# A change to a kernel

A Trainium2 kernel in Tile for eight cores. Each change is traced through the code before it is run; then its result is given, and at the end why.

## The inputs

From the reference program:

~~~python
kernel_name = 'mk_seq_preln_d1_jaxref_r8_b6d8a0'
~~~

The reference program's inputs, by name, type and shape, before any split over the cores:

~~~text
L0_attn_x: bfloat16 [16, 512, 128]
L0_attn_wq: bfloat16 [128, 128]
L0_attn_wk: bfloat16 [128, 128]
L0_attn_wv: bfloat16 [128, 128]
L0_attn_wo: bfloat16 [128, 128]
L0_ffn_wqkv: bfloat16 [2, 128, 1536]
L0_ffn_q_scale: bfloat16 [2, 64]
L0_ffn_k_scale: bfloat16 [2, 64]
L0_ffn_wo: bfloat16 [2, 512, 128]
L0_ffn_ln_g: bfloat16 [2, 128]
L0_ffn_ln_b: bfloat16 [2, 128]
L0_ffn_w1: bfloat16 [2, 128, 682]
L0_ffn_b1: bfloat16 [2, 682]
L0_ffn_w2: bfloat16 [2, 341, 128]
L0_ffn_b2: bfloat16 [2, 128]
~~~

## The kernel

This version passes the check below. Lines that stand in the diff are not repeated here, as marked.

~~~python
# ... lines 1 to 13 stand in the diff
    return {"L0_attn_x": (("core_a", "core_b", "hbm"), None, None)}
def _tables():
    bf = ml_dtypes.bfloat16
# ... lines 17 to 27 stand in the diff
        for p, kind in enumerate(parts):
            for d in range(8):
                tab[:, p, d] = cos[d] if kind == "A" else sin[d]
                for g in range(4):
                    for j in range(4):
                        base = (4 * g + j) * 8
                        if kind == "A":
                            perm[base + d, g, j, p, d] = 1.0
                        elif d % 2 == 0:
                            perm[base + d + 1, g, j, p, d] = -1.0
# ... lines 38 to 44 stand in the diff
    base = (half + 0.4 * 64) / (1.4 * 64)
    scale = base[None, :] ** ((pos - S // 2) / 32.0)[:, None]
# ... lines 47 to 73 stand in the diff
    out = outs[0]
# ... lines 75 to 131 stand in the diff
            nc.tensor.matmul(pt[:], lhsT=w1a[:, i, :], rhs=C["perm" + n], start=True, stop=True)
            wT[n] = cp.tile([P, 512], BF, name="wT" + n)
            nc.vector.tensor_copy(wT[n][:], pt[:])
        wvo = cp.tile([P, 2, D], BF, name="wvo")
        pt = pm((P, 2, D))
# ... lines 137 to 229 stand in the diff
            r = rows
            for i, o in enumerate((0, 128, 256, 384)):
                nc.tensor.matmul(pc[:, i:i + 1], lhsT=r[:, l, o:o + P], rhs=one[:], start=True, stop=True)
            col = cp.tile([P, 16], F32, name=f"col{l}")
# ... lines 234 to 240 stand in the diff
                    cs = part * HID + a
                    nc.tensor.matmul(pc[0:n, ci:ci + 1], lhsT=r[:, l, 512 + cs:512 + cs + n], rhs=one[:], start=True, stop=False)
                    nc.tensor.matmul(pc[0:n, ci:ci + 1], lhsT=w1r[:, l, cs:cs + n], rhs=lb[:], start=False, stop=True)
                    nc.vector.tensor_copy(col[0:n, ci:ci + 1], pc[0:n, ci:ci + 1])
# ... lines 245 to 403 stand in the diff
                              in_=every[:, r, :].rearrange("p (c d) -> p c d", d=D))
~~~

## The check

Each version is built for the chip and then run in the instruction-level simulator with its race detector on. The run must end, and the outputs must be finite and agree with the reference within bounds. A version can fail by a data race, a semaphore race, a deadlock, NaN or inf, wrong values, a read of memory that it has not written, or a refusal by the build. The simulator fills memory that was never written with NaN and refuses most reads of bytes that still belong to an earlier tile. Tile gives a tile its slot at its first write; tiles of one tag take their slots in the order in which the code first writes them, while other ready work may be reordered; a deadlock over slots is found when the kernel is built. The race detector takes semaphore waits and drains, with what follows from them, as order. Queue order serves between TensorE's matmuls and transposes, except in the row-tile case below; on another engine it does not order a compute instruction's write after an earlier compute instruction's read, whatever the distance. It also counts as data races, when nothing orders them, two engines on one PSUM bank and 32-partition quadrant, reads included; two matmuls from different row tiles of one tiling mode into one bank and quadrant; and two Pool instructions in which different Q7 cores both read or both write the same 16 partitions, the cores being counted from each operand's start partition. A wait on an engine's compute instruction covers its earlier compute instructions. Most reads of SBUF or PSUM bytes last written under another tensor's name are refused, padding included.

## Change 1, to the kernel above

~~~diff
--- before.py
+++ after.py
@@ -1,13 +1,15 @@
 import math
+from contextlib import ExitStack
 import numpy as np
 import ml_dtypes
 import concourse.tile as tile
 from concourse import bass, mybir
 BF = mybir.dt.bfloat16
 F32 = mybir.dt.float32
+I32 = mybir.dt.int32
 ACTF = mybir.ActivationFunctionType
 ALU = mybir.AluOpType
-NB, S, D = 2, 512, 128
+NB, S, D, HS = 2, 512, 128, 256
 HID = 341
 RG = [list(range(8))]
 def input_shard_spec():
@@ -17,11 +19,17 @@
     c = {}
     c["ident"] = np.eye(128)
     c["cmat"] = np.eye(128) - 1.0 / 128
+    c["inv128"] = np.full((128, 1), 1.0 / 128)
+    sel = np.zeros((128, 2))
+    sel[:64, 0] = 1
+    sel[64:, 1] = 1
+    c["sel"] = sel
     pos = np.arange(S)
     fr = 1.0 / 10000.0 ** (np.arange(0, 8, 2) / 8.0)
     ang = np.repeat(pos[:, None] * fr[None, :], 2, axis=-1)
     cos, sin = np.cos(ang).T, np.sin(ang).T
     kinds = {"q": "ABAB", "k": "AABB"}
+    tabs = {}
     for nm, parts in kinds.items():
         perm = np.zeros((128, 4, 4, 4, 8))
         tab = np.zeros((4, 4, 8, S))
@@ -38,7 +46,8 @@
                         else:
                             perm[base + d - 1, g, j, p, d] = 1.0
         c["perm" + nm] = perm.reshape(128, 512)
-        c["tab" + nm] = tab.reshape(128, S)
+        tabs[nm] = tab.reshape(128, S)
+    c["tabq"], c["tabk"] = tabs["q"], tabs["k"]
     half = np.arange(0, 64, 2)
     inv = 1.0 / 10000.0 ** (half / 64.0)
     f = pos[:, None] * inv[None, :]
@@ -47,27 +56,19 @@
     def dup(a):
         a = np.concatenate([a, a], axis=1).T
         return np.concatenate([a, a], axis=0)
-    c["cq"], c["sq"] = dup(np.cos(f) * scale), dup(np.sin(f) * scale)
-    c["ck"], c["sk"] = dup(np.cos(f) / scale), dup(np.sin(f) / scale)
     rot = np.zeros((128, 128))
     for h in range(2):
         for d in range(32):
             rot[h * 64 + d + 32, h * 64 + d] = -1.0
             rot[h * 64 + d, h * 64 + d + 32] = 1.0
     c["rot"] = rot
-    ssel = np.zeros((128, 8, 128))
     esel = np.zeros((128, 8, 128))
     for i in range(8):
         for h in range(2):
-            ssel[64 * h:64 * h + 64, i, 2 * i + h] = 1
             esel[2 * i + h, i, 64 * h:64 * h + 64] = 1
-    c["ssel"], c["esel"] = ssel.reshape(128, -1), esel.reshape(128, -1)
-    r = np.arange(64)
-    m = np.zeros((128, 64))
-    m[:64] = r[:, None] >= r[None, :]
-    m[64:] = r[:, None] <= r[None, :]
-    c["mask"] = m
-    c["inv128"] = np.full((128, 1), 1.0 / 128)
+    c["esel"] = esel.reshape(128, -1)
+    c["cq"], c["ck"] = dup(np.cos(f) * scale), dup(np.cos(f) / scale)
+    c["sq"], c["sk"] = dup(np.sin(f) * scale), dup(np.sin(f) / scale)
     return {k: np.ascontiguousarray(v.astype(np.float32).astype(bf)) for k, v in c.items()}
 def kernel(tc, ins, outs):
     nc = tc.nc
@@ -75,57 +76,88 @@
     P = 128
     tabs = _tables()
     names = list(tabs)
-    widths = [tabs[n].shape[1] for n in names]
+    off = {}
+    o = 0
+    for n in names:
+        off[n] = o
+        o += tabs[n].shape[1]
     packed = np.concatenate([tabs[n] for n in names], axis=1)
     cst_d = nc.inline_tensor(packed, name="cst_pack")
-    from contextlib import ExitStack
     with ExitStack() as es:
         cp = es.enter_context(tc.sbuf_pool(name="consts", bufs=1))
         wk = es.enter_context(tc.sbuf_pool(name="work", bufs=2))
+        wbs = [es.enter_context(tc.sbuf_pool(name=f"wk{b}", bufs=1)) for b in range(NB)]
         ps_s = es.enter_context(tc.psum_pool(name="ps_s", bufs=2))
         ps_m = es.enter_context(tc.psum_pool(name="ps_m", bufs=3))
         ps_a = es.enter_context(tc.psum_pool(name="ps_a", bufs=1))
         def pm(shape=(P, 512), dt=F32):
             return ps_m.tile(list(shape), dt, name="pm", tag="pm")
-        x_sb = cp.tile([P, NB * 4, D], BF, name="x_sb")
-        xin = ins["L0_attn_x"].rearrange("b (t p) d -> p (b t) d", p=P)
-        for b in range(NB):
-            nc.sync.dma_start(out=x_sb[:, 4 * b:4 * b + 4, :], in_=xin[:, 4 * b:4 * b + 4, :])
+        def psc(shape=(P, 2, 512)):
+            return ps_s.tile(list(shape), F32, name="sc", tag="sc")
+        x_sb = cp.tile([P, NB, 4, D], BF, name="x_sb")
+        xin = ins["L0_attn_x"].rearrange("b (t p) d -> p b t d", p=P)
         cst = cp.tile([P, packed.shape[1]], BF, name="cst")
-        C = {}
-        o = 0
-        for n, w in zip(names, widths):
-            C[n] = cst[:, o:o + w]
-            o += w
-        n1 = sum(widths[:2])
-        n2 = n1 + sum(widths[2:6])
-        for a, e in ((0, n1), (n1, n2), (n2, packed.shape[1])):
-            nc.scalar.dma_start(out=cst[:, a:e], in_=cst_d[:, a:e])
+        C = {n: cst[:, off[n]:off[n] + tabs[n].shape[1]] for n in names}
+        def cload(eng, a, e):
+            eng.dma_start(out=cst[:, a:e], in_=cst_d[:, a:e])
         w1a = cp.tile([P, 4, D], BF, name="w1a")
-        for i, n in enumerate(("wq", "wk", "wv", "wo")):
+        nc.sync.dma_start(out=x_sb[:, 0], in_=xin[:, 0])
+        cload(nc.scalar, 0, off["permq"])
+        for i, n in enumerate(("wq", "wk")):
             nc.sync.dma_start(out=w1a[:, i, :], in_=ins["L0_attn_" + n][:, :])
-        wqkv = cp.tile([P, 2, 1536], BF, name="wqkv")
-        nc.gpsimd.dma_start(out=wqkv[:], in_=ins["L0_ffn_wqkv"].rearrange("l d n -> d l n"))
-        wo2 = cp.tile([P, 2, 4, D], BF, name="wo2")
-        nc.gpsimd.dma_start(out=wo2[:].rearrange("p l g n -> p (l g) n"), in_=ins["L0_ffn_wo"].rearrange("l (g p) n -> p (l g) n", p=P))
-        w1r = cp.tile([P, 2, 2 * HID], BF, name="w1r")
-        nc.gpsimd.dma_start(out=w1r[:], in_=ins["L0_ffn_w1"].rearrange("l d n -> d l n"))
-        w2 = cp.tile([P, 2, 3, D], BF, name="w2")
-        nc.gpsimd.memset(w2[:, :, 2, :], 0.0)
-        for l in range(2):
-            nc.sync.dma_start(out=w2[:, l, 0:2, :], in_=ins["L0_ffn_w2"][l, 0:256, :].rearrange("(g p) n -> p g n", p=P))
-        nc.sync.dma_start(out=w2[0:85, :, 2, :], in_=ins["L0_ffn_w2"][:, 256:341, :].rearrange("l p n -> p l n"))
-        nc.sync.dma_start(out=w2[96:97, :, 2, :], in_=ins["L0_ffn_b2"][:, :].unsqueeze(0))
+        cload(nc.scalar, off["permq"], off["tabq"])
+        for i, n in enumerate(("wv", "wo")):
+            nc.sync.dma_start(out=w1a[:, 2 + i, :], in_=ins["L0_attn_" + n][:, :])
+        cload(nc.scalar, off["tabq"], off["rot"])
+        nc.sync.dma_start(out=x_sb[:, 1], in_=xin[:, 1])
         rows = cp.tile([1, 2, 512 + 2 * HID], BF, name="rows")
         for i, n in enumerate(("q_scale", "q_scale", "k_scale", "k_scale")):
             nc.sync.dma_start(out=rows[:, :, 64 * i:64 * i + 64], in_=ins["L0_ffn_" + n][:, :].unsqueeze(0))
         nc.sync.dma_start(out=rows[:, :, 256:384], in_=ins["L0_ffn_ln_g"][:, :].unsqueeze(0))
         nc.sync.dma_start(out=rows[:, :, 384:512], in_=ins["L0_ffn_ln_b"][:, :].unsqueeze(0))
         nc.sync.dma_start(out=rows[:, :, 512:], in_=ins["L0_ffn_b1"][:, :].unsqueeze(0))
+        wqkv = cp.tile([P, 2, 1536], BF, name="wqkv")
+        w1r = cp.tile([P, 2, 2 * HID], BF, name="w1r")
+        wo2 = cp.tile([P, 2, 4, D], BF, name="wo2")
+        w2 = cp.tile([P, 2, 3, D], BF, name="w2")
+        nc.sync.dma_start(out=wqkv[:, 0], in_=ins["L0_ffn_wqkv"][0])
+        cload(nc.sync, off["rot"], off["cq"])
+        cload(nc.sync, off["cq"], packed.shape[1])
+        nc.sync.dma_start(out=wo2[:].rearrange("p l g n -> p (l g) n"), in_=ins["L0_ffn_wo"].rearrange("l (g p) n -> p (l g) n", p=P))
+        nc.sync.dma_start(out=w1r[:], in_=ins["L0_ffn_w1"].rearrange("l d n -> d l n"))
+        nc.gpsimd.memset(w2[:, :, 2, :], 0.0)
+        for l in range(2):
+            nc.sync.dma_start(out=w2[:, l, 0:2, :], in_=ins["L0_ffn_w2"][l, 0:256, :].rearrange("(g p) n -> p g n", p=P))
+        nc.sync.dma_start(out=w2[0:85, :, 2, :], in_=ins["L0_ffn_w2"][:, 256:341, :].rearrange("l p n -> p l n"))
+        nc.sync.dma_start(out=w2[96:97, :, 2, :], in_=ins["L0_ffn_b2"][:, :].unsqueeze(0))
+        nc.sync.dma_start(out=wqkv[:, 1], in_=ins["L0_ffn_wqkv"][1])
         one = cp.tile([1, 1], BF, name="one")
         nc.vector.memset(one[:], 1.0)
-        eps = cp.tile([P, 1], F32, name="eps")
-        nc.vector.memset(eps[:], 1e-5)
+        mhalf = cp.tile([P, 4], F32, name="mhalf")
+        nc.vector.memset(mhalf[:], -0.5)
+        x1T = [cp.tile([P, NB, HS], F32, name=f"x1T{h}") for h in range(2)]
+        xfT = [cp.tile([P, NB, HS], F32, name=f"xfT{h}") for h in range(2)]
+        fin = cp.tile([P, NB, 4, D], BF, name="fin")
+        kTs, vos, ves, rnTs = {}, {}, {}, {}
+        for b in range(NB):
+            rnTs[b] = cp.tile([P, HS], BF, name=f"rnT{b}")
+            nc.gpsimd.memset(rnTs[b][:], 0.0)
+            for l in range(2):
+                kTs[b, l] = cp.tile([P, 4, 64 + S], BF, name=f"kT{b}{l}")
+                nc.gpsimd.memset(kTs[b, l][:, :, 0:64], 0.0)
+                vos[b, l] = cp.tile([P, 4, 8, 65], BF, name=f"vo{b}{l}")
+                nc.gpsimd.memset(vos[b, l][:, :, :, 64:65], 1.0)
+                ves[b, l] = cp.tile([P, 4, 8, 65], BF, name=f"ve{b}{l}")
+                nc.gpsimd.memset(ves[b, l][0:64, 0, :, :], 0.0)
+        hids = []
+        for h in range(2):
+            hid = cp.tile([P, 3, S], BF, name=f"hid{h}")
+            nc.gpsimd.memset(hid[64:128, 2, :], 0.0)
+            nc.gpsimd.memset(hid[96:97, 2, :], 1.0)
+            hids.append(hid)
+        carry = [cp.tile([P, NB, 1], BF, name=f"carry{s}") for s in range(4)]
+        id32 = cp.tile([P, P], F32, name="id32")
+        nc.gpsimd.tensor_copy(id32[:], C["ident"])
         wT = {}
         for i, n in enumerate(("q", "k")):
             pt = pm()
@@ -137,93 +169,118 @@
         for i in range(2):
             nc.tensor.matmul(pt[:, i, :], lhsT=w1a[:, 2 + i, :], rhs=C["ident"], start=True, stop=True)
         nc.vector.tensor_copy(wvo[:], pt[:])
-        def rsqrt(dst, src, tmp, bias):
-            nc.scalar.activation(tmp, src, ACTF.Ln, bias=bias)
-            nc.scalar.activation(dst, tmp, ACTF.Exp, scale=-0.5)
-        def ln_tok(src, dst, dt):
-            st = wk.tile([P, 4, 6], F32, name="st")
-            mv = wk.tile([P, 4, 2], F32, name="mv")
-            for t in range(4):
-                nc.vector.bn_stats(out=st[:, t, :], in_=src[:, t, :])
+        A1 = {}
+        def proj1(b):
+            wb = wbs[b]
+            xs = x_sb[:, b]
+            st = wb.tile([P, 4, 6], F32, name="st")
+            mv = wb.tile([P, 4, 2], F32, name="mv")
+            for t in range(4):
+                nc.vector.bn_stats(out=st[:, t, :], in_=xs[:, t, :])
             for t in range(4):
                 nc.vector.bn_aggr(out=mv[:, t, :], in_=st[:, t, :])
-            rs = wk.tile([P, 4, 2], F32, name="rs")
-            rsqrt(rs[:, :, 1], mv[:, :, 1], rs[:, :, 0], eps[:])
-            for t in range(4):
-                nc.vector.tensor_scalar(dst[:, t, :], src[:, t, :], mv[:, t, 0:1], rs[:, t, 1:2],
+            ve_ = wb.tile([P, 4], F32, name="ve_")
+            rs = wb.tile([P, 4], F32, name="rs")
+            nc.vector.tensor_scalar(ve_[:], mv[:, :, 1], 1e-5, None, op0=ALU.add)
+            nc.gpsimd.tensor_tensor(rs[:], ve_[:], mhalf[:], op=ALU.pow)
+            xn = wb.tile([P, 4, D], BF, name="xn")
+            for t in range(4):
+                nc.vector.tensor_scalar(xn[:, t, :], xs[:, t, :], mv[:, t, 0:1], rs[:, t:t + 1],
                                         op0=ALU.subtract, op1=ALU.mult)
-        def transpose4(src, pt):
-            for t in range(4):
-                nc.tensor.transpose(pt[:, t * P:(t + 1) * P], src[:, t, :], C["ident"])
-        x1 = cp.tile([P, NB * 4, D], F32, name="x1")
-        xf = cp.tile([P, NB * 4, D], F32, name="xf")
-        fin = cp.tile([P, NB * 4, D], BF, name="fin")
-        def attn1(b):
-            xs = x_sb[:, 4 * b:4 * b + 4, :]
-            xn = wk.tile([P, 4, D], BF, name="xn")
-            ln_tok(xs, xn[:], BF)
             pt = pm(dt=BF)
-            transpose4(xn, pt)
-            xnT = wk.tile([P, S], BF, name="xnT")
+            for t in range(4):
+                nc.tensor.transpose(pt[:, t * P:(t + 1) * P], xn[:, t, :], C["ident"])
+            xnT = wb.tile([P, S], BF, name="xnT")
             nc.vector.tensor_copy(xnT[:], pt[:])
-            v = wk.tile([P, 4, 16, 9], BF, name="v")
+            v = wb.tile([P, 4, 16, 9], BF, name="v")
             nc.gpsimd.memset(v[:, :, :, 8:9], 1.0)
+            qk = wb.tile([P, 4, 2, S], BF, name="qk")
+            def qkp(g):
+                pt = psc()
+                for i, n in enumerate(("q", "k")):
+                    nc.tensor.matmul(pt[:, i, :], lhsT=wT[n][:, g * P:(g + 1) * P], rhs=xnT[:], start=True, stop=True)
+                nc.vector.tensor_tensor(qk[:, g], pt[:], cst[:, off["tabq"]:off["tabq"] + 2 * S].rearrange("p (a s) -> p a s", a=2),
+                                        op=ALU.mult)
+            qkp(0)
             pv = pm((P, 4, D))
             for t in range(4):
                 nc.tensor.matmul(pv[:, t, :], lhsT=xnT[:, t * P:(t + 1) * P], rhs=wvo[:, 0, :], start=True, stop=True)
             nc.vector.tensor_copy(v[:, :, :, 0:8], pv[:].rearrange("p t (h d) -> p t h d", d=8))
-            merged = wk.tile([P, 4, D], BF, name="merged")
+            for g in range(1, 4):
+                qkp(g)
+            A1[b] = (qk, v)
+        def attn1(b, h):
+            wb = wbs[b]
+            qk, v = A1[b]
+            av = ps_a.tile([P, 2, 16, 9], F32, name="av", tag="pa")
+            units = (((0, 256), (1, 128)),) if h == 0 else (((0, 256), (1, 256)), ((2, 256), (3, 128)))
             for g in range(4):
-                qk = {}
-                for n in ("q", "k"):
-                    pt = pm()
-                    nc.tensor.matmul(pt[:], lhsT=wT[n][:, g * P:(g + 1) * P], rhs=xnT[:], start=True, stop=True)
-                    qk[n] = wk.tile([P, S], BF, name="qk" + n)
-                    nc.vector.tensor_tensor(qk[n][:], pt[:], C["tab" + n], op=ALU.mult)
-                av = ps_a.tile([P, 4, 4, 9], F32, name="av", tag="pa")
                 for jp in range(2):
                     js = (2 * jp, 2 * jp + 1)
-                    pr = wk.tile([P, 2, 1280], BF, name="pr")
-                    cols = {}
-                    for pb, parts in ((0, ((0, 0),)), (512, ((0, 1), (384, 3))), (1024, ((0, 2),))):
-                        sc = ps_s.tile([P, 2, 512], F32, name="sc", tag="sc")
-                        wtot = 0
-                        for off, kt in parts:
-                            w = S - kt * P
+                    where = {}
+                    for un, parts in enumerate(units):
+                        sc = psc()
+                        for pi, (kt, w) in enumerate(parts):
                             for i, j in enumerate(js):
                                 r = slice(32 * j, 32 * j + 32)
-                                nc.tensor.matmul(sc[:, i, off:off + w], lhsT=qk["k"][r, kt * P:(kt + 1) * P],
-                                                 rhs=qk["q"][r, kt * P:S], start=True, stop=True)
-                            cols[kt] = pb + off
-                            wtot = max(wtot, off + w)
-                        nc.scalar.activation(pr[:, :, pb:pb + wtot], sc[:, :, 0:wtot], ACTF.Exp, scale=1.0 / math.sqrt(8.0))
-                        for off, kt in parts:
-                            dg = pr[:, :, pb + off:pb + off + P]
-                            nc.gpsimd.affine_select(out=dg, in_=dg, pattern=[[0, 2], [1, P]], compare_op=ALU.is_ge,
+                                nc.tensor.matmul(sc[:, i, 256 * pi:256 * pi + w], lhsT=qk[r, g, 1, kt * P:(kt + 1) * P],
+                                                 rhs=qk[r, g, 0, HS * (h + 1) - w:HS * (h + 1)], start=True, stop=True)
+                        wt = 256 + parts[1][1]
+                        pr = wk.tile([P, 2, 2, 256], BF, name=f"pr{un}")
+                        nc.scalar.activation(pr[:].rearrange("p i a c -> p i (a c)")[:, :, 0:wt], sc[:, :, 0:wt], ACTF.Exp,
+                                             scale=1.0 / math.sqrt(8.0))
+                        if un == len(units) - 1:
+                            dg = pr[:, :, :, 0:P]
+                            nc.gpsimd.affine_select(out=dg, in_=dg, pattern=[[0, 2], [0, 2], [1, P]], compare_op=ALU.is_ge,
                                                     fill=0.0, base=0, channel_multiplier=-1)
+                        for pi, (kt, w) in enumerate(parts):
+                            where[kt] = (pr, pi, w)
                     for i, j in enumerate(js):
-                        h = 4 * g + j
-                        for qt in range(4):
+                        hd = 4 * g + j
+                        for q2 in range(2):
+                            qt = 2 * h + q2
                             for kt in range(qt + 1):
-                                c0 = cols[kt] + (qt - kt) * P
-                                nc.tensor.matmul(av[:, qt, j, :], lhsT=pr[:, i, c0:c0 + P], rhs=v[:, kt, h, :],
+                                pr, pi, w = where[kt]
+                                c0 = w - HS + q2 * P
+                                nc.tensor.matmul(av[:, q2, hd, :], lhsT=pr[:, i, pi, c0:c0 + P], rhs=v[:, kt, hd, :],
                                                  start=(kt == 0), stop=(kt == qt))
-                rl = wk.tile([P, 4, 4], F32, name="rl")
-                nc.vector.reciprocal(rl[:], av[:, :, :, 8])
-                nc.vector.tensor_tensor(
-                    merged[:, :, 32 * g:32 * g + 32].rearrange("p t (h d) -> p t h d", d=8), av[:, :, :, 0:8],
-                    rl[:].unsqueeze(3).to_broadcast([P, 4, 4, 8]), op=ALU.mult)
-            pt = pm(dt=BF)
-            transpose4(merged, pt)
-            mT = wk.tile([P, S], BF, name="mT")
+            rl = wb.tile([P, 2, 16], F32, name="rl")
+            merged = wb.tile([P, 2, 16, 8], BF, name="merged")
+            nc.vector.reciprocal(rl[:], av[:, :, :, 8])
+            nc.vector.tensor_tensor(merged[:], av[:, :, :, 0:8], rl[:].unsqueeze(3).to_broadcast([P, 2, 16, 8]), op=ALU.mult)
+            pt = pm((P, HS), BF)
+            for t in range(2):
+                nc.tensor.transpose(pt[:, t * P:(t + 1) * P], merged[:, t].rearrange("p h d -> p (h d)"), C["ident"])
+            mT = wb.tile([P, HS], BF, name="mT")
             nc.vector.tensor_copy(mT[:], pt[:])
-            py = pm((P, 4, D))
-            for t in range(4):
-                nc.tensor.matmul(py[:, t, :], lhsT=mT[:, t * P:(t + 1) * P], rhs=wvo[:, 1, :], start=True, stop=True)
-            xb = x1[:, 4 * b:4 * b + 4, :]
-            nc.vector.tensor_tensor(xb, py[:], xs, op=ALU.add)
-            ln_tok(xb, xf[:, 4 * b:4 * b + 4, :], F32)
-        lw = []
+            py = pm((P, HS))
+            nc.tensor.matmul(py[:], lhsT=wvo[:, 1, :], rhs=mT[:], start=True, stop=False)
+            for t in range(2):
+                nc.tensor.matmul(py[:, t * P:(t + 1) * P], lhsT=x_sb[:, b, 2 * h + t, :], rhs=C["ident"], start=False, stop=(t == 1))
+            nc.vector.tensor_copy(x1T[h][:, b, :], py[:])
+        def lnT(src):
+            hc = pm((P, NB, HS))
+            nc.tensor.matmul(hc[:], lhsT=C["cmat"], rhs=src, start=True, stop=True)
+            hs = wk.tile([P, S], BF, name="hs")
+            nc.scalar.activation(hs[:], hc[:].rearrange("p b t -> p (b t)"), ACTF.Square)
+            vr = pm((P, 4))
+            for t in range(4):
+                nc.tensor.matmul(vr[:, t:t + 1], lhsT=hs[:, t * P:(t + 1) * P], rhs=C["inv128"], start=True, stop=True)
+            r0 = wk.tile([P, 4], F32, name="r0")
+            rb4 = wk.tile([P, 4], BF, name="rb4")
+            nc.vector.tensor_scalar(r0[:], vr[:], 1e-5, None, op0=ALU.add)
+            nc.gpsimd.tensor_tensor(rb4[:], r0[:], mhalf[:], op=ALU.pow)
+            pb = pm((P, 4, P))
+            for t in range(4):
+                nc.tensor.matmul(pb[:, t, :], lhsT=rb4[:, t:t + 1].to_broadcast([P, P]), rhs=C["ident"], start=True, stop=True)
+            rb = wk.tile([P, NB, HS], BF, name="rbm")
+            nc.scalar.copy(rb[:], pb[:].rearrange("p (b t) q -> p b (t q)", b=NB))
+            return hc, rb
+        def ln2(h):
+            x1b = wk.tile([P, NB, HS], BF, name="x1b")
+            nc.scalar.copy(x1b[:], x1T[h][:])
+            hc, rb = lnT(x1b[:])
+            nc.vector.tensor_tensor(xfT[h][:], hc[:], rb[:], op=ALU.mult)
         def prep(l):
             w = {}
             pc = pm((P, 16))
@@ -234,7 +291,6 @@
             nc.vector.tensor_copy(col[:, 0:4], pc[:, 0:4])
             lb = cp.tile([P, 1], BF, name=f"lb{l}")
             nc.vector.tensor_copy(lb[:], pc[:, 3:4])
-            hts = []
             for part in range(2):
                 for i, (a, n) in enumerate(((0, 128), (128, 128), (256, 85))):
                     ci = 4 + part * 3 + i
@@ -245,159 +301,186 @@
             w["col"] = col
             w["w1"] = cp.tile([P, 2 * HID], BF, name=f"w1g{l}")
             nc.vector.tensor_scalar(w["w1"][:], w1r[:, l, :], col[:, 2:3], None, op0=ALU.mult)
-            for n, src, ci in (("cq", "cq", 0), ("sq", "sq", 0), ("ck", "ck", 1), ("sk", "sk", 1)):
-                w[n] = cp.tile([P, S], BF, name=f"{n}{l}")
-                nc.vector.tensor_scalar(w[n][:], C[src], col[:, ci:ci + 1], None, op0=ALU.mult)
+            w["c"] = cp.tile([P, 2, S], BF, name=f"tc{l}")
+            w["s"] = cp.tile([P, 2, S], BF, name=f"ts{l}")
+            for n in ("c", "s"):
+                for i, m in enumerate(("q", "k")):
+                    nc.vector.tensor_scalar(w[n][:, i, :], C[n + m], col[:, i:i + 1], None, op0=ALU.mult)
             return w
-        def to_T(b):
-            xbf = wk.tile([P, 4, D], BF, name="xbf")
-            nc.gpsimd.tensor_copy(xbf[:], xf[:, 4 * b:4 * b + 4, :])
-            pt = pm(dt=BF)
-            transpose4(xbf, pt)
-            hT = wk.tile([P, S], BF, name="hT")
-            nc.gpsimd.memset(hT[64:128, 0:1], 0.0)
-            nc.vector.tensor_copy(hT[0:64, :], pt[0:64, :])
-            nc.vector.tensor_copy(hT[64:128, 1:S], pt[64:128, 0:S - 1])
+        def to_h(h, s):
+            hT = wk.tile([P, NB, HS + 2], BF, name=f"hT{h}")
+            if h == 0:
+                nc.gpsimd.memset(hT[64:128, :, 0:1], 0.0)
+            else:
+                nc.gpsimd.tensor_copy(hT[64:128, :, 0:1], carry[s][64:128])
+            nc.vector.tensor_copy(hT[64:128, :, 1:HS + 1], xfT[h][64:128])
+            nc.vector.tensor_copy(hT[0:64, :, 0:HS], xfT[h][0:64])
+            if h == 0:
+                nc.gpsimd.tensor_copy(carry[s][64:128], hT[64:128, :, HS:HS + 1])
             return hT
-        vbufs = []
-        for b in range(NB):
-            kT = cp.tile([P, 4, 64 + S], BF, name=f"kT{b}")
-            nc.gpsimd.memset(kT[:, :, 0:64], 0.0)
-            vo = cp.tile([P, 4, 8, 65], BF, name=f"vo{b}")
-            nc.gpsimd.memset(vo[:, :, :, 64:65], 1.0)
-            ve = cp.tile([P, 4, 8, 65], BF, name=f"ve{b}")
-            nc.gpsimd.memset(ve[0:64, 0, :, :], 0.0)
-            rnT = cp.tile([P, S], BF, name=f"rnT{b}")
-            nc.gpsimd.memset(rnT[:], 0.0)
-            hid = cp.tile([P, 3, S], BF, name=f"hid{b}")
-            nc.gpsimd.memset(hid[64:128, 2, :], 0.0)
-            nc.gpsimd.memset(hid[96:97, 2, :], 1.0)
-            vbufs.append((kT, vo, ve, hid, rnT))
-        def attn2(b, l, w):
-            kT, vo, ve, hid, rnT = vbufs[b]
-            hT = to_T(b)
-            A = {}
-            sqs = {}
-            ss = ps_a.tile([P, S], F32, name="ss", tag="pa")
-            qkA = wk.tile([P, 8, S], BF, name="qkA")
-            for i in range(8):
-                pt = pm()
-                nc.tensor.matmul(pt[:], lhsT=wqkv[:, l, i * P:(i + 1) * P], rhs=hT[:], start=True, stop=True)
-                nc.scalar.copy(qkA[:, i, :], pt[:])
-                sqt = wk.tile([P, S], BF, name="sqt")
-                nc.vector.tensor_tensor(sqt[:], qkA[:, i, :], qkA[:, i, :], op=ALU.mult)
-                nc.tensor.matmul(ss[:], lhsT=C["ssel"][:, i * P:(i + 1) * P], rhs=sqt[:], start=(i == 0), stop=(i == 7))
-            for t in range(4):
-                pt = pm()
-                nc.tensor.matmul(pt[:], lhsT=hT[:, t * P:(t + 1) * P], rhs=wqkv[:, l, 1024:1536], start=True, stop=True)
-                nc.vector.tensor_copy(vo[:, t, :, 0:64], pt[:].rearrange("p (h d) -> p h d", d=64))
-            nc.sync.dma_start(out=ve[64:128, :, :, :], in_=vo[0:64, :, :, :])
-            nc.sync.dma_start(out=ve[0:64, 1:4, :, :], in_=vo[64:128, 0:3, :, :])
-            rn = wk.tile([16, S], F32, name="rn")
-            nc.vector.tensor_scalar(rn[:], ss[0:16, :], 1e-24, None, op0=ALU.max)
-            nc.scalar.activation(rn[:], rn[:], ACTF.Ln)
-            nc.scalar.activation(rnT[0:16, :], rn[:], ACTF.Exp, scale=-0.5)
-            qT = wk.tile([P, 4, S], BF, name="qT")
-            for i in range(8):
-                ct, st = (w["cq"], w["sq"]) if i < 4 else (w["ck"], w["sk"])
-                t1 = wk.tile([P, S], BF, name="t1")
-                t2 = wk.tile([P, S], BF, name="t2")
-                nc.vector.tensor_tensor(t1[:], qkA[:, i, :], ct[:], op=ALU.mult)
-                nc.gpsimd.tensor_tensor(t2[:], qkA[:, i, :], st[:], op=ALU.mult)
-                pb = pm()
-                nc.tensor.matmul(pb[:], lhsT=C["esel"][:, i * P:(i + 1) * P], rhs=rnT[:], start=True, stop=True)
-                rb = wk.tile([P, S], BF, name="rb")
+        def attn2(b, h, l, w, hTall):
+            wb = wbs[b]
+            hT = hTall[:, b, 0:HS]
+            kT, vo, ve, rnT = kTs[b, l], vos[b, l], ves[b, l], rnTs[b]
+            qkA = wb.tile([P, 2, 2, 2, HS], BF, name="qkA")
+            ss = pm((P, 2, 16))
+            for gp in range(2):
+                pt = psc((P, 2, 2, HS))
+                for a in range(2):
+                    for j in range(2):
+                        c0 = a * 512 + (2 * gp + j) * P
+                        nc.tensor.matmul(pt[:, a, j, :], lhsT=wqkv[:, l, c0:c0 + P], rhs=hT, start=True, stop=True)
+                nc.scalar.copy(qkA[:, gp], pt[:])
+                sqt = wb.tile([P, 2, 2, HS], BF, name="sqt")
+                nc.gpsimd.tensor_tensor(sqt[:], qkA[:, gp], qkA[:, gp], op=ALU.mult)
+                for a in range(2):
+                    for j in range(2):
+                        for t in range(2):
+                            ci = 8 * a + 4 * gp + 2 * j
+                            nc.tensor.matmul(ss[:, t, ci:ci + 2], lhsT=sqt[:, a, j, t * P:(t + 1) * P], rhs=C["sel"], start=True, stop=True)
+            pv = psc((P, 2, 512))
+            for t in range(2):
+                nc.tensor.matmul(pv[:, t, :], lhsT=hT[:, t * P:(t + 1) * P], rhs=wqkv[:, l, 1024:1536], start=True, stop=True)
+            t0 = 2 * h
+            nc.vector.tensor_copy(vo[:, t0:t0 + 2, :, 0:64], pv[:].rearrange("p t (h d) -> p t h d", d=64))
+            nc.sync.dma_start(out=ve[64:128, t0:t0 + 2], in_=vo[0:64, t0:t0 + 2])
+            if h == 0:
+                nc.sync.dma_start(out=ve[0:64, 1:3], in_=vo[64:128, 0:2])
+            else:
+                nc.sync.dma_start(out=ve[0:64, 3:4], in_=vo[64:128, 2:3])
+            xr = wb.tile([P, 32], F32, name="xr")
+            nc.vector.tensor_scalar(xr[:], ss[:].rearrange("p t c -> p (t c)"), 1e-24, None, op0=ALU.max)
+            yi = wb.tile([P, 32], I32, name="yi")
+            nc.vector.tensor_scalar(yi[:], xr[:].bitcast(I32), 1, None, op0=ALU.logical_shift_right)
+            y = wb.tile([P, 32], F32, name="y")
+            nc.vector.tensor_scalar(y[:].bitcast(I32), yi[:], -1.0, float(0x5F3759DF), op0=ALU.mult, op1=ALU.add)
+            tt = wb.tile([P, 32], F32, name="tt")
+            yb = wb.tile([P, 2, 16], BF, name="yb")
+            for it in range(3):
+                nc.vector.tensor_tensor(tt[:], y[:], y[:], op=ALU.mult)
+                nc.vector.scalar_tensor_tensor(tt[:], tt[:], -0.5, xr[:], op0=ALU.mult, op1=ALU.mult)
+                dst = y[:] if it < 2 else yb[:].rearrange("p t c -> p (t c)")
+                nc.vector.scalar_tensor_tensor(dst, tt[:], 1.5, y[:], op0=ALU.add, op1=ALU.mult)
+            pr_ = pm((16, HS), BF)
+            for t in range(2):
+                nc.tensor.transpose(pr_[:, t * P:(t + 1) * P], yb[:, t, :], C["ident"])
+            nc.vector.tensor_copy(rnT[0:16, :], pr_[:])
+            qT = wb.tile([P, 4, HS], BF, name="qT")
+            for gp in range(2):
+                t1 = wb.tile([P, 2, 2, HS], BF, name="t1")
+                t2 = wb.tile([P, 2, 2, HS], BF, name="t2")
+                hsl = slice(h * HS, (h + 1) * HS)
+                nc.vector.tensor_tensor(t1[:], qkA[:, gp], w["c"][:, :, hsl].unsqueeze(2).to_broadcast([P, 2, 2, HS]), op=ALU.mult)
+                nc.vector.tensor_tensor(t2[:], qkA[:, gp], w["s"][:, :, hsl].unsqueeze(2).to_broadcast([P, 2, 2, HS]), op=ALU.mult)
+                pb = psc((P, 2, 2, HS))
+                for a in range(2):
+                    for j in range(2):
+                        i = 4 * a + 2 * gp + j
+                        nc.tensor.matmul(pb[:, a, j, :], lhsT=C["esel"][:, i * P:(i + 1) * P], rhs=rnT[:], start=True, stop=True)
+                rb = wb.tile([P, 2, 2, HS], BF, name="rb")
                 nc.scalar.copy(rb[:], pb[:])
-                pq = pm()
-                nc.tensor.matmul(pq[:], lhsT=C["ident"], rhs=t1[:], start=True, stop=False)
-                nc.tensor.matmul(pq[:], lhsT=C["rot"], rhs=t2[:], start=False, stop=True)
-                dst = qT[:, i, :] if i < 4 else kT[:, i - 4, 64:64 + S]
-                nc.vector.tensor_tensor(dst, pq[:], rb[:], op=ALU.mult)
-            on = wk.tile([P, 4, 8, 64], BF, name="on")
-            for g in range(4):
-                sc = ps_s.tile([P, 2, 8, 64], F32, name="sc2", tag="sc")
-                for wd in range(8):
-                    for i in range(2):
-                        r = slice(64 * i, 64 * i + 64)
-                        nc.tensor.matmul(sc[:, i, wd, :], lhsT=kT[r, g, 64 * wd:64 * wd + 128],
-                                         rhs=qT[r, g, 64 * wd:64 * wd + 64], start=True, stop=True)
-                p2 = wk.tile([P, 16, 64], BF, name="p2")
-                nc.scalar.activation(p2[:], sc[:].rearrange("p a w q -> p (a w) q"), ACTF.Exp, scale=8.0)
-                nc.vector.scalar_tensor_tensor(p2[:], p2[:], 1e30, C["mask"].unsqueeze(1).to_broadcast([P, 16, 64]),
-                                               op0=ALU.min, op1=ALU.mult)
-                for mh in range(2):
-                    po = pm((P, 2, 2, 65))
-                    for m2 in range(2):
-                        m = 2 * mh + m2
+                for a in range(2):
+                    pq = pm((P, 2, HS))
+                    nc.tensor.matmul(pq[:], lhsT=C["ident"], rhs=t1[:, a], start=True, stop=False)
+                    nc.tensor.matmul(pq[:], lhsT=C["rot"], rhs=t2[:, a], start=False, stop=True)
+                    dst = qT[:, 2 * gp:2 * gp + 2, :] if a == 0 else kT[:, 2 * gp:2 * gp + 2, 64 + h * HS:64 + (h + 1) * HS]
+                    nc.vector.tensor_tensor(dst, pq[:], rb[:, a], op=ALU.mult)
+            on = wb.tile([P, 2, 8, 64], BF, name="on")
+            for gp in range(2):
+                sc = psc((P, 2, 2, 4, 64))
+                for j in range(2):
+                    g = 2 * gp + j
+                    for w4 in range(4):
+                        wd = 4 * h + w4
+                        for i in range(2):
+                            r = slice(64 * i, 64 * i + 64)
+                            nc.tensor.matmul(sc[:, i, j, w4, :], lhsT=kT[r, g, 64 * wd:64 * wd + 128],
+                                             rhs=qT[r, g, 64 * w4:64 * w4 + 64], start=True, stop=True)
+                p2 = wb.tile([P, 2, 2, 4, 64], BF, name="p2")
+                nc.scalar.activation(p2[:], sc[:], ACTF.Exp, scale=8.0)
+                pf = p2[:].rearrange("p i j w q -> p (i j w) q")
+                nc.gpsimd.affine_select(out=pf[0:64], in_=pf[0:64], pattern=[[0, 16], [-1, 64]], compare_op=ALU.is_ge,
+                                        fill=0.0, base=0, channel_multiplier=1)
+                nc.gpsimd.affine_select(out=pf[64:128], in_=pf[64:128], pattern=[[0, 16], [1, 64]], compare_op=ALU.is_ge,
+                                        fill=0.0, base=0, channel_multiplier=-1)
+                for m2 in range(2):
+                    m = 2 * h + m2
+                    po = pm((P, 4, 65))
+                    for j in range(2):
                         for i in range(2):
                             for par in range(2):
-                                wd = 2 * m + par
-                                vv = (vo if par else ve)[:, m, 2 * g + i, :]
-                                nc.tensor.matmul(po[64 * par:64 * par + 64, m2, i, :], lhsT=p2[:, 8 * i + wd, :], rhs=vv,
+                                vv = (vo if par else ve)[:, m, 4 * gp + 2 * j + i, :]
+                                nc.tensor.matmul(po[64 * par:64 * par + 64, 2 * j + i, :], lhsT=p2[:, i, j, 2 * m2 + par, :], rhs=vv,
                                                  start=True, stop=True)
-                    rl = wk.tile([P, 2, 2], F32, name="rl2")
-                    nc.vector.reciprocal(rl[:], po[:, :, :, 64])
-                    nc.vector.tensor_tensor(on[:, 2 * mh:2 * mh + 2, 2 * g:2 * g + 2, :], po[:, :, :, 0:64],
-                                            rl[:].unsqueeze(3).to_broadcast([P, 2, 2, 64]), op=ALU.mult)
-            oT = wk.tile([P, 4, S], BF, name="oT")
+                    rl = wb.tile([P, 4], F32, name="rl2")
+                    nc.vector.reciprocal(rl[:], po[:, :, 64])
+                    nc.vector.tensor_tensor(on[:, m2, 4 * gp:4 * gp + 4, :], po[:, :, 0:64],
+                                            rl[:].unsqueeze(2).to_broadcast([P, 4, 64]), op=ALU.mult)
+            oT = wb.tile([P, 4, HS], BF, name="oT")
+            pt = pm((P, 4, HS), BF)
             for g in range(4):
-                pt = pm(dt=BF)
-                for t in range(4):
-                    nc.tensor.transpose(pt[:, t * P:(t + 1) * P], on[:, t, 2 * g:2 * g + 2, :].rearrange("p h d -> p (h d)"), C["ident"])
-                nc.vector.tensor_copy(oT[:, g, :], pt[:])
-            py = pm((P, 4, D))
-            for t in range(4):
-                for g in range(4):
-                    nc.tensor.matmul(py[:, t, :], lhsT=oT[:, g, t * P:(t + 1) * P], rhs=wo2[:, l, g, :], start=(g == 0), stop=(g == 3))
-            xb = xf[:, 4 * b:4 * b + 4, :]
-            nc.vector.tensor_tensor(xb, py[:], xb, op=ALU.add)
-        def mlp(b, l, w):
-            kT, vo, ve, hid, rnT = vbufs[b]
-            hT = to_T(b)
-            hc = pm()
-            nc.tensor.matmul(hc[:], lhsT=C["cmat"], rhs=hT[:], start=True, stop=True)
-            hs = wk.tile([P, S], BF, name="hs")
-            nc.scalar.activation(hs[:], hc[:], ACTF.Square)
-            vr = ps_a.tile([P, 4], F32, name="vr", tag="pa")
-            for t in range(4):
-                nc.tensor.matmul(vr[:, t:t + 1], lhsT=hs[:, t * P:(t + 1) * P], rhs=C["inv128"], start=True, stop=True)
-            r0 = wk.tile([P, 4], F32, name="r0")
-            rb4 = wk.tile([P, 4], BF, name="rb4")
-            rsqrt(rb4[:], vr[:], r0[:], eps[:])
-            pb = pm((P, 4, P))
-            for t in range(4):
-                nc.tensor.matmul(pb[:, t, :], lhsT=rb4[:, t:t + 1].to_broadcast([P, P]), rhs=C["ident"], start=True, stop=True)
-            rb = wk.tile([P, S], BF, name="rbm")
-            nc.scalar.copy(rb[:], pb[:].rearrange("p t q -> p (t q)"))
-            hn = wk.tile([P, S], BF, name="hn")
+                for t in range(2):
+                    nc.tensor.transpose(pt[:, g, t * P:(t + 1) * P], on[:, t, 2 * g:2 * g + 2, :].rearrange("p h d -> p (h d)"), C["ident"])
+            nc.vector.tensor_copy(oT[:], pt[:])
+            py = pm((P, HS))
+            for g in range(4):
+                nc.tensor.matmul(py[:], lhsT=wo2[:, l, g, :], rhs=oT[:, g, :], start=(g == 0), stop=(g == 3))
+            nc.vector.tensor_tensor(xfT[h][:, b, :], py[:], xfT[h][:, b, :], op=ALU.add)
+        def mlp(h, l, w):
+            hid = hids[h]
+            hT = to_h(h, 2 * l + 1)
+            hc, rb = lnT(hT[:, :, 0:HS])
+            hn = wk.tile([P, NB, HS], BF, name="hn")
             nc.vector.tensor_tensor(hn[:], hc[:], rb[:], op=ALU.mult)
+            hn = hn[:].rearrange("p b t -> p (b t)")
+            if l == 1:
+                xx = wk.tile([P, NB, HS], F32, name="xx")
+                nc.gpsimd.tensor_tensor(xx[:], xfT[h][:], x1T[h][:], op=ALU.add)
             col = w["col"]
             for i, (a, n) in enumerate(((0, 128), (128, 128), (256, 85))):
                 pg = pm()
-                nc.tensor.matmul(pg[0:n, :], lhsT=w["w1"][:, HID + a:HID + a + n], rhs=hn[:], start=True, stop=True)
+                nc.tensor.matmul(pg[0:n, :], lhsT=w["w1"][:, HID + a:HID + a + n], rhs=hn, start=True, stop=True)
                 gl = wk.tile([P, S], BF, name="gl")
                 nc.scalar.activation(gl[0:n, :], pg[0:n, :], ACTF.Gelu, bias=col[0:n, 7 + i:8 + i])
                 pa = pm()
-                nc.tensor.matmul(pa[0:n, :], lhsT=w["w1"][:, a:a + n], rhs=hn[:], start=True, stop=True)
+                nc.tensor.matmul(pa[0:n, :], lhsT=w["w1"][:, a:a + n], rhs=hn, start=True, stop=True)
                 nc.vector.scalar_tensor_tensor(hid[0:n, i, :], pa[0:n, :], col[0:n, 4 + i:5 + i], gl[0:n, :], op0=ALU.add, op1=ALU.mult)
-            py = pm((P, 4, D))
-            for t in range(4):
+            if l == 0:
+                py = pm((P, NB, HS))
                 for i, k in enumerate((128, 128, 97)):
-                    nc.tensor.matmul(py[:, t, :], lhsT=hid[0:k, i, t * P:(t + 1) * P], rhs=w2[0:k, l, i, :], start=(i == 0), stop=(i == 2))
-            xb = xf[:, 4 * b:4 * b + 4, :]
-            nc.vector.tensor_tensor(xb, py[:], xb, op=ALU.add)
-        attn1(0)
+                    nc.tensor.matmul(py[:], lhsT=w2[0:k, l, i, :], rhs=hid[0:k, i, :], start=(i == 0), stop=(i == 2))
+                nc.vector.tensor_tensor(xfT[h][:], py[:], xfT[h][:], op=ALU.add)
+            else:
+                py = pm((P, NB, 2, D))
+                for b in range(NB):
+                    for t in range(2):
+                        c0 = b * HS + t * P
+                        for i, k in enumerate((128, 128, 97)):
+                            nc.tensor.matmul(py[:, b, t, :], lhsT=hid[0:k, i, c0:c0 + P], rhs=w2[0:k, l, i, :], start=(i == 0), stop=False)
+                        nc.tensor.matmul(py[:, b, t, :], lhsT=xx[:, b, t * P:(t + 1) * P], rhs=id32[:], start=False, stop=True)
+                nc.vector.tensor_copy(fin[:, :, 2 * h:2 * h + 2, :], py[:])
+        def layer(h, l):
+            hT = to_h(h, 2 * l)
+            for b in range(NB):
+                attn2(b, h, l, lw[l], hT)
+            mlp(h, l, lw[l])
+        proj1(0)
+        attn1(0, 0)
+        proj1(1)
+        attn1(1, 0)
         lw = [prep(0), prep(1)]
-        attn1(1)
-        for b in range(NB):
-            for l in range(2):
-                attn2(b, l, lw[l])
-                mlp(b, l, lw[l])
-            nc.vector.tensor_tensor(fin[:, 4 * b:4 * b + 4, :], xf[:, 4 * b:4 * b + 4, :], x1[:, 4 * b:4 * b + 4, :], op=ALU.add)
+        ln2(0)
+        layer(0, 0)
+        attn1(0, 1)
+        layer(0, 1)
+        attn1(1, 1)
+        ln2(1)
+        layer(1, 0)
+        layer(1, 1)
         every = cp.tile([P, 8, NB * 4 * D], BF, name="every")
         with tc.collective(replica_groups=RG, shared_outs=[every[:]], sems=1) as cc:
             (recv,) = cc.sems
-            cc.remote_dma_broadcast_einops(every[:], fin[:].rearrange("p t d -> p (t d)"), remote_sem=recv, repeat="R p f -> S p R f")
+            cc.remote_dma_broadcast_einops(every[:], fin[:].rearrange("p b t d -> p (b t d)"), remote_sem=recv, repeat="R p f -> S p R f")
             cc.wait_inc(recv, 16, acquire=[every[:]])
         for r in range(8):
             nc.sync.dma_start(out=out[2 * r:2 * r + 2].rearrange("b (t p) d -> p (b t) d", p=P),
~~~

### Trace

**1. Hunks in order.**
- Tables: `ssel` and `mask` go, `sel` arrives; `tabq`/`tabk` become adjacent, and `cq, ck, sq, sk` come last.
- Pools: `wbs` adds one SBUF pool per batch (`bufs=1`); the PSUM pools keep 2, 3 and 1 buffers.
- Loads: gpsimd DMAs move to sync, and constants arrive in five slices.
- Persistent tiles: `x1T`, `xfT`, `kTs`, `vos`, `ves`, `rnTs`, `hids`, `carry`, `id32`.
- `proj1`/`attn1`: `qk` and `v` are kept per batch; the scores are taken per half sequence.
- `lnT`/`ln2`, `to_h`, `attn2`, `mlp`: transposed residual, Newton inverse root, Pool selects in place of the mask.
- Tail: new call order; `fin` is written in `mlp`.

**2. Constant offsets.** Are all columns loaded, with `tabk` right after `tabq`? Offsets: ident 0, cmat 128, inv128 256, sel 257, permq 259, permk 771, tabq 1283, tabk 1795, rot 2307, esel 2435, cq 3459, ck 3971, sq 4483, sk 4995, end 5507. The slices are 0–259, 259–1283, 1283–2307, 2307–3459 and 3459–5507. No gap remains, and the 1024-column read from 1283 covers both tables. Starts at odd elements are aligned for bf16.

**3. PSUM.** `psc` is 4096 bytes, two banks; with two buffers that is four. `pm` takes three and `ps_a` one (`av` is 2*16*9*4 = 1152 bytes). The sum is eight. For slots of `pm`, `lnT` holds `hc`, then `vr`, then `pb`: three live at once, and `vr` ends after `r0`. `attn2` holds `ss` only until `xr`. No slot cycle appears.

**4. Row tiles.** In `attn1`, `sc[:, i, 256 * pi:256 * pi + w]` places j = 2jp+i in bank i, so the row tiles 32j of a pair lie in different banks. In `attn2`, `sc[:, i, j, w4, :]` has 2*4*64*4 = 2048 bytes per i, again one bank per row tile. `po` splits by column tile with all 128 rows in use. A later tile in the slot follows the ScalarE read of the earlier one.

**5. `attn1` indices.** With h=0, kt0 takes queries 0–255 and kt1 128–255; wt = 384 and every column read was written. q2=1, kt=1 gives c0 = 128-256+128 = 0. With h=1, unit 1 has kt2 at 256–511 and kt3 at 384–511; the diagonals both sit in columns 0–127, where `affine_select` works. qt=3, kt=3 gives c0 = 0. The groups in `av` finish one after another, so a later `start` clears only bits of finished groups.

**6. Accumulation in `py`.** `attn1` opens all 256 columns with `start=True`, then adds each half with `start=False`: the bits are set, so it adds. In `mlp` with l=1 each (b,t) group has three bf16 matmuls and one fp32 matmul with both operands fp32. The groups are sequential, so nothing is lost.

**7. Halves and carry.** `hT` columns 0–255 are written: partitions 0–63 directly, 64–127 as column 0 plus 1–256. For h=0, `carry[s]` takes column 256, that is token 255; h=1 reads it later in code order. For `ve` at h=1, m=2 has its lower half from the h=0 copy `1:3` and m=3 from `3:4`; the upper half comes from `t0:t0 + 2`. The ones column in `vos` is memset. Closed.

**8. Inverse root.** `ci = 8a+4gp+2j` over two t fills all 32 columns of `ss`, matching `esel[2*i+h]` with i = 4a+2gp+j. The seed is rounded in fp32, and three Newton steps repair that. Pool `pow` has both inputs in SBUF, so no PSUM rule is hit; the Trainium skill does not say whether Pool takes this operation.

**9. Masks.** The lower select keeps p >= q. The upper has base 0 and keeps q >= p only if the channel counts from partition 64, the operand's start. No printed line settles that; it stays a small risk. The dropped `min` matters for values of `p2` above 1e30, whether kept or selected away.

**10. SBUF.** Several large tiles doubled. Does everything still fit? All pools are open together, and each name has its own slots. Bytes per partition, rounded to 32.
- `consts`: x_sb 2048, cst 11040, w1a 1024, rows 4800, wqkv 6144, w1r 2752, wo2 2048, w2 1536, one and mhalf 64: 31456. x1T 4096, xfT 4096, fin 2048, rnT 1024: 42720. Four kT of 4608 are 18432; four vo of 4160 are 16640; ve the same: 94432. hid 6144, carry 128, id32 512, wT 2048, wvo 512: 103776. col 128, lb 64, w1g 2752, tc and ts 8192: 114912. every 16384: 131296.
- `work`: pr0 2048, pr1 2048, hs 1024, r0 32, rb4 32, rbm 1024, x1b 1024, hT0 1056, hT1 1056, hn 1024, xx 2048, gl 1024: 13440, twice 26880.
- each `wk{b}`: st, mv, ve_, rs 192; xn and xnT 2048; v 1152; qk 8192; rl 128; merged 512; mT 512; qkA 4096; sqt 2048; xr, yi, y, tt 512; yb 64; qT, t1, t2, rb, on, p2, oT 14336; rl2 32. That is 33824, twice 67648.

The total is 225824 bytes, 220.5 KiB.

**11. The limit.** The Trainium skill's SBUF page gives 224 KiB active on trn2 and about 208 KiB (212992 bytes) after the descriptor scratch. The excess is 12832 bytes. Could the scratch vanish because no gpsimd DMA remains? The page states the reserve as fixed, and nothing in the kernel turns it off. The old version, summed roughly, lies near 194 KiB, below the limit. Padding cannot account for 12 KiB.

**12. Weighing.** Dataflow, PSUM banks and halves close. The space excess is met first, at the build, on every schedule; the channel base of the upper `affine_select` comes behind it. The forecast is a refusal for lack of SBUF space. The doubt is whether the 16 KiB reserve really applies, since the total would fit in 224 KiB.

Verdict before the run: the build refuses it (chance of passing: 36 in 100).

### Result

The version was refused by the build.

~~~text
ValueError: Not enough space for pool "wk1" with 33.03125 kb per partition, max_allocated=0 in MemoryType.SB. There was 20.34375 kb per partition left
Pool allocated at kernel.py:99
~~~

## Trying a fix

Steps 10 and 11 of the trace found this: 33.03125 kb is step 10's 33824 bytes for `wk1`, and the 20.34375 kb left is 20832, so 12992 bytes are missing. Halving `work`, 13440 bytes per buffer, supplies them, since no tag in it needs two live tiles.

~~~diff
--- before.py
+++ after.py
@@ -86,5 +86,5 @@
     with ExitStack() as es:
         cp = es.enter_context(tc.sbuf_pool(name="consts", bufs=1))
-        wk = es.enter_context(tc.sbuf_pool(name="work", bufs=2))
+        wk = es.enter_context(tc.sbuf_pool(name="work", bufs=1))
         wbs = [es.enter_context(tc.sbuf_pool(name=f"wk{b}", bufs=1)) for b in range(NB)]
         ps_s = es.enter_context(tc.psum_pool(name="ps_s", bufs=2))
~~~

The space left for `wk1` grows from 20832 to 34272 bytes against 33824 wanted, so 448 stay free. In `pr0`, `pr1`, `hT0`, `hT1`, `gl` and the rest, every reader of a tile precedes the next tile's first write in code order, so one buffer should give no slot cycle. The refusal may have hidden a second fault: the upper `affine_select` could count channels from partition 0, or `pow` on Pool could be refused. Chance of passing: 72 in 100.

The patched version passed the check.

The run confirms that the space now suffices and that one buffer per tag in `work` causes no slot deadlock in this version; the patched version was not run on a chip. The patch cures the fault. It gives up the overlap of successive tiles, such as `pr0` or `gl`, in that pool. Sharing between batches `qT`, `t1`, `t2`, `rb`, `on`, `p2` and `oT`, 14336 bytes, is an untested alternative. Both hidden faults that the forecast feared did not appear.

## Why change 1 failed

Pools open together must fit in one partition together: that rule comes from the build's message, the limit of about 208 KiB from the skill's SBUF page. Before the change `kT`, `vo` and `ve` existed once per batch; keeping them per layer too adds 25856 bytes. The work space did not grow: 95104 bytes before, 94528 over the three work pools after it.

On a chip. The build refuses this version, so no program exists and nothing reaches a chip.

The trace in hindsight. The forecast was right. Steps 10 and 11 decided it; step 10's sums recount exactly.

False steps:
- Step 3, "three live at once": `vr` ends at `r0`, `rb4` needs `r0` and `pb` needs `rb4`, so at most two live.
- Step 4, "follows the ScalarE read": the `psc` tiles of `qkp` in `proj1` and of `pv` in `attn2` share those slots and are read by VectorE.
- Step 11, "The excess is 12832 bytes": the message gives 33824 - 20832 = 12992. The implied capacity, 212832 bytes, is 160 below 208 KiB, which no printed line explains.
- Step 11, "near 194 KiB": the old kernel's printed tiles sum to 203104 bytes, 198.3 KiB.

The result settles the doubt over the 16 KiB reserve: about that much is withheld although no printed line of the new version calls `nc.gpsimd.dma_start`. Step 9's upper select is unchanged in the patched version, whose outputs agreed with the reference, so in the simulator the channel does count from the operand's start. Its remark on the dropped `min` is a guess. Step 8's open point is met as far as the check goes: the Pool `pow` lines are unchanged and passed.

To carry over. When a change splits a pool or keeps tiles per batch and layer, add up every tag times its buffers over all pools open together, and compare the sum with about 208 KiB per partition rather than 224 KiB.
